# A change to a kernel

A Trainium2 kernel in raw Bass. Each change is traced through the code before it is run; then its result is given, and at the end why.

## The inputs

The reference program's inputs, by name, type and shape:

~~~text
L0_attn_x: float32 [4, 512, 128]
L0_attn_Wq: float32 [128, 128]
L0_attn_bq: float32 [128]
L0_attn_Wk: float32 [2, 128, 128]
L0_attn_bk: float32 [2, 128]
L0_attn_Wv: float32 [2, 128, 128]
L0_attn_bv: float32 [2, 128]
L0_attn_Wo: float32 [128, 128]
L0_attn_bo: float32 [128]
L0_attn_ln_g: float32 [128]
L0_attn_ln_b: float32 [128]
L0_ffn_gate_w: float32 [32, 128]
L0_ffn_gate_bias: float32 [32]
L0_ffn_expert_gate: float32 [32, 64, 128]
L0_ffn_expert_up: float32 [32, 64, 128]
L0_ffn_expert_down: float32 [32, 128, 64]
L0_ffn_shared_gate: float32 [128, 128]
L0_ffn_shared_up: float32 [128, 128]
L0_ffn_shared_down: float32 [128, 128]
L1_attn_W_up: float32 [128, 128]
L1_attn_W_v: float32 [128, 128]
L1_attn_W_proj: float32 [128, 128]
L1_attn_identity: float32 [128]
L1_attn_W_scan_raw: float32 [128, 128]
L1_ffn_gate_w: float32 [8, 128]
L1_ffn_gate_b: float32 [8]
L1_ffn_w1: float32 [8, 128, 512]
L1_ffn_b1: float32 [8, 512]
L1_ffn_w2: float32 [8, 512, 128]
L1_ffn_b2: float32 [8, 128]
~~~

## The kernel

This version passes the check below. Parts that the changes do not touch are left out, as marked.

~~~python
from contextlib import ExitStack
import numpy as np
import concourse.bass as bass
from concourse import mybir
F32 = mybir.dt.float32
BF16 = mybir.dt.bfloat16
F32R = mybir.dt.float32r
ALU = mybir.AluOpType
ACT = mybir.ActivationFunctionType
AX_X = mybir.AxisListType.X
P = 128
B, N = 4, 512
TB = N // P
NT = B * TB
# ... lines 15 to 18 left out
E1, H1 = 8, 512
HC = H1 // P
HEADS, HD = 16, 8
LANES, LD = 4, 32
LEVELS = 9
PAD = N // 2
LN_EPS = 1e-5
RMS_EPS = 1e-8
ROUTED = 2.5
FAR = -2.0 ** 127
# ... lines 29 to 34 stand in the diff
         (4.15415638, -3.08875796, 0.578332236), (3.85835916, -2.88082531, 0.554631634),
         (3.0495984, -2.2849888, 0.487060827), (2.11205594, -1.49383647, 0.400102503),
         (1.87838366, -1.2537545, 0.375375648), (1.87500002, -1.25000002, 0.375000005)]
POLAR_PER_BATCH = len(POLAR) // B
# ... lines 39 to 55 left out
def build(nc, x_d, cols_d, rows_d, gate0_bias_d, gate1_bias_d, attn_w_d, gate0_d, wg_d, wu_d, wd_d,
          scan_raw_d, l1_w_d, gate1_d, w1_d, b1_d, w2_d, b2_d, out_d):
    ctx = ExitStack()
    with ctx:
# ... lines 60 to 64 left out
        used = {0: 0, 1: 0}
# ... lines 66 to 74 left out
        bank = [ctx.enter_context(nc.psum_tensor(f"bank{k}", [P, 512], F32)) for k in range(8)]
# ... lines 76 to 78 left out
        gate1_bias = sb("gate1_bias", [P, E1])
# ... lines 80 to 85 left out
        l1_w = sb("l1_w", [P, 3, P])
        gate1_w = sb("gate1_w", [P, E1])
# ... lines 88 to 90 left out
        b2 = sb("b2", [E1, P])
        ident = sb("ident", [P, P])
# ... lines 93 to 98 left out
        coef = sb("coef", [P, 3 * len(POLAR)])
        x = sb("x", [P, NT, P])
        xn = carve(0, [P, NT, P + 1])
        xnT = sb("xnT", [P, B * N])
# ... lines 103 to 109 left out
        ln_var = sb("ln_var", [P, NT])
# ... lines 111 to 139 left out
        m1 = carve(0, [P, B, 2 * P])
        m1row = carve(0, [P, B, 2 * P])[0:1]
# ... lines 142 to 144 left out
        used[0] = mark
# ... lines 146 to 158 left out
        logits1 = sb("logits1", [P, NT, E1])
        lmax = sb("lmax", [P, NT])
        lsum = sb("lsum", [P, NT])
        lrec = sb("lrec", [P, NT])
        gate1 = sb("gate1", [P, NT, E1])
        xT = carve(1, [P, B, PAD + N])
        x_tok = carve(1, [P, B, TB, P])
        left_tok = carve(1, [P, B, TB, P])
        leftT = carve(1, [P, B, N])
        sumT = carve(1, [P, B, N])
        mark = used[1]
        xn1 = carve(1, [P, NT, P])
        used[1] = mark
        prod = carve(1, [P, 2, TB, LANES, LANES, LD])
        score = carve(1, [P, 2, TB, LANES, LANES])
        v_tok = carve(1, [P, 2, TB, P])
        smax = sb("smax", [P, 2, TB, LANES])
        ssub = carve(1, [P, 2, TB, LANES, LANES])
# ... lines 177 to 182 stand in the diff
        erank = carve(1, [P, NT, E1])
        emask = carve(1, [P, NT, E1])
        probs1 = carve(1, [P, NT, E1])
        used[1] = mark
# ... lines 187 to 198 left out
        gate1T = carve(1, [P, B * N])[0:E1]
        used[1] = mark
# ... lines 201 to 203 left out
        acc = carve(1, [P, NT, P])
        qvT = leftT
        gl1 = z_sq
        S = {}
        def s(name):
            if name not in S:
                S[name] = sem(name)
            return S[name]
        for name in (
            "ld_x0 ld_x1 ld_x2 ld_x3 ld_w1_0 ld_w1_1 ld_w1_2 ld_w1_3 ld_scan ld_small ld_l1 st_out const "
            "polar_const polar_sq_done polar_sum_mm polar_sum_cp polar_r_done polar_x0 ln_stat ln_var_done "
            "ln_pow ln_norm xnT_mm xnT_cp wfold wog_done borow_mm borow_cp gram_mm gram_cp m1_mm m1_cp st_mm "
            "st0_cp st_cp mq_mm mq_cp at_mm at_stat at_var at_pow at_norm atT_mm atT_cp so_mm so_cp logit_mm "
# ... lines 217 to 228 stand in the diff
        @block.sync
        def _(sp):
            xv = x_d.rearrange("b (j p) c -> p b j c", p=P)
            for b in range(B):
# ... lines 233 to 239 left out
            sp.dma_start(wg[:], wg_d).then_inc(s("ld_wg"), 16)
            sp.dma_start(wu[:], wu_d).then_inc(s("ld_wu"), 16)
            sp.dma_start(wd[:], wd_d).then_inc(s("ld_wd"), 16)
            sp.dma_start(l1_w[:], l1_w_d).then_inc(s("ld_l1"), 16)
            sp.dma_start(gate1_w[:], gate1_d).then_inc(s("ld_l1"), 16)
            sp.dma_start(gate1_bias[:], gate1_bias_d.partition_broadcast(P)).then_inc(s("ld_l1"), 16)
            sp.dma_start(b1[:], b1_d).then_inc(s("ld_l1"), 16)
            sp.dma_start(b2[:], b2_d).then_inc(s("ld_l1"), 16)
            for c in range(HC):
                sp.dma_start(w1[:, c], w1_d[0, :, c]).then_inc(s(f"ld_w1_{c}"), 16)
            sp.dma_start(w2[:], w2_d[:, 0]).then_inc(s("ld_w2"), 16)
            with sp.Fori(0, E1 - 1) as e:
                for c in range(HC):
                    sp.wait_ge(s("ffn_up"), e * (B * HC) + (B - 1) * HC + c + 1)
                    sp.dma_start(w1[:, c], w1_d[bass.ds(e + 1, 1), :, c].rearrange("e p h -> (e p) h")).then_inc(s(f"ld_w1_{c}"), 16)
                sp.wait_ge(s("ffn_down"), (e + 1) * B)
                sp.dma_start(w2[:], w2_d[:, bass.ds(e + 1, 1)].rearrange("p e c o -> p (e c) o")).then_inc(s("ld_w2"), 16)
            ov = out_d.rearrange("b (j p) c -> p b j c", p=P)
            for b in range(B):
                sp.wait_ge(s("o_done"), b + 1)
                sp.dma_start(ov[:, b], x[:, b * TB:(b + 1) * TB, :]).then_inc(s("st_out"), 16)
            sp.wait_ge(s("st_out"), 16 * B)
        LD_SMALL, LD_L1 = 16 * 5, 16 * 5
        @block.gpsimd
# ... lines 264 to 289 stand in the diff
            n += 1
            pool.wait_ge(cdone, n)
            g.affine_select(out=hm, in_=hm, compare_op=ALU.is_ge, fill=0.0, base=HD - 1,
                            pattern=[[HD, HEADS], [0, HD]], channel_multiplier=-1).then_inc(cdone, 1)
            n += 1
            for part in range(3):
                v = pair_sel[part * E0:(part + 1) * E0]
                pool.wait_ge(cdone, n)
                g.affine_select(out=v, in_=v, compare_op=ALU.not_equal, fill=1.0, base=0,
# ... lines 299 to 304 stand in the diff
                g.tensor_tensor(xnT_lo[:, part], xnT[:, part], xnT_hi[:, part], ALU.subtract).then_inc(s("xnT_lo_done"), 1)
            for m, (w, loaded) in enumerate(((wg, "ld_wg"), (wu, "ld_wu"))):
                pool.wait_ge(s(loaded), 16)
                g.tensor_copy(wgu_hi[:, m], w[:]).then_inc(s("w_hi_done"), 1)
                pool.wait_ge(s("w_hi_done"), m + 1)
                g.tensor_tensor(wgu_lo[:, m], w[:], wgu_hi[:, m], ALU.subtract).then_inc(s("w_lo_done"), 1)
            pool.wait_ge(s("ld_small"), LD_SMALL)
            pool.wait_ge(cdone, n)
            pool.wait_ge(s("x1_done"), B)
            for b in range(B):
                g.tensor_scalar(xT[:, b, 0:PAD], ones[:, 0:1].broadcast_to([P, PAD]), cols[:, 3:4], 1.0,
                                ALU.mult, ALU.mult).then_inc(s("pad_done"), 1)
            def sum_inputs(k, b):
                pool.wait_ge(s("leftT_cp"), k + 1)
                g.tensor_tensor(sumT[:, b], leftT[:, b], xT[:, b, PAD:PAD + N],
                                ALU.add).then_inc(s("sum_done"), 1)
            def last_product(k, b):
                pool.wait_ge(s("left_tok_cp"), k + 1)
                pool.wait_ge(s("xtok_done"), k + 1)
# ... lines 324 to 327 left out
            def last_mix(k, b):
# ... lines 329 to 343 left out
                g.tensor_tensor(z_r[:, b % 2], z_rs[:, b % 2], inv_lane[:], ALU.mult).then_inc(s("zr_done"), 1)
# ... lines 345 to 351 left out
                g.tensor_tensor(x_tok[:, b], zn[:], left_tok[:, b], ALU.add).then_inc(s("xtok_done"), 1)
            def slot(k, b, this=True, before=True, before2=True, ahead=True):
                if before:
                    halve_mix(k - 1, (b - 1) % B)
                if before2:
                    rms_factor(k - 2, (b - 2) % B)
                    scale_z(k - 2, (b - 2) % B)
                    new_state(k - 2, (b - 2) % B)
                if ahead:
                    sum_inputs(k + 1, (b + 1) % B)
                    last_product(k + 1, (b + 1) % B)
                if this:
                    last_mix(k, b)
# ... lines 365 to 367 left out
            pool.wait_ge(s("const"), CONSTS)
# ... lines 369 to 375 left out
            slot(top * B + 1, 1)
            slot(top * B + 2, 2)
            slot(top * B + 3, 3, ahead=False)
            slot(top * B + 4, 0, this=False, ahead=False)
            slot(top * B + 5, 1, this=False, before=False, ahead=False)
        @block.tensor
        def _(pe):
            def mm(out, lhsT, rhs, start=True, stop=True):
# ... lines 384 to 390 stand in the diff
                pe.wait_ge(s("ln_norm"), b + 1)
                if b == 3:
                    pe.wait_ge(s("polar_sum_cp"), 1)
                for j in range(TB):
                    last = tr(bank[4 + b][:, j * P:(j + 1) * P], xn[:, b * TB + j, 0:P])
                last.then_inc(s("xnT_mm"), 1)
            pe.wait_ge(s("ld_small"), LD_SMALL)
            pe.wait_ge(s("xnT_cp"), B)
# ... lines 399 to 404 stand in the diff
                for j in range(TB):
                    last = mm(bank[b][0:1, 256:256 + P], ones[:, 0:1], xn[:, b * TB + j, 0:P], j == 0, j == TB - 1)
                last.then_inc(s("gram_mm"), 1)
# ... lines 408 to 410 left out
            for b in range(B):
                pe.wait_ge(s("gram_cp"), b + 1)
                mm(bank[4 + b][:, 0:256], gram[:, b, 0:P], wv, True, False)
                mm(bank[4 + b][:, 0:256], srow[:, b], rows[:, 256:512], False, True)
                mm(bank[4 + b][0:1, 256:512], gram[:, b, P:P + 1], wv, True, False)
                last = mm(bank[4 + b][0:1, 256:512], tokens_n[:], rows[:, 256:512], False, True)
                last.then_inc(s("m1_mm"), 1)
            for b in range(B):
                pe.wait_ge(s("m1_cp"), b + 1)
# ... lines 420 to 470 left out
            def down(n, u, third, batch):
# ... lines 472 to 497 left out
            def turn(i):
                for p in turn_positions(i):
# ... lines 500 to 507 left out
                    if u >= 1:
                        sel = pair_sel[:, 2 * (u - 1):2 * u].rearrange("p e i -> p (e i)")
                        mm(bank[4 + k][:], sel, gate0T[:, tokens]).then_inc(s("gb_mm"), 1)
                    if not is_turn(i, -1) or u >= 2:
                        down(n - 2, (u - 2) % UNITS, (p - 2 if p >= 2 else p - 2 + UNITS) % 3, batch)
# ... lines 513 to 517 left out
                turn(i)
            turn(B - 1)
            for u in range(UNITS - 2, UNITS):
# ... lines 521 to 560 stand in the diff
                for j in range(TB):
                    last = tr(bank[0][:, j * P:(j + 1) * P], x_tok[:, b, j])
                last.then_inc(s("state_mm"), 1)
            def left_tokens(k, b):
                pe.wait_ge(s("leftT_cp"), k + 1)
                after(pe, s("prod_done"), k)
                for j in range(TB):
                    last = tr(bank[1][:, j * P:(j + 1) * P], leftT[:, b, j * P:(j + 1) * P])
                last.then_inc(s("left_mm"), 1)
            def values(k, b):
                pe.wait_ge(s("sum_done"), k + 1)
# ... lines 572 to 574 left out
                last.then_inc(s("v_mm"), 1)
            def expert_up(e, blk, c):
                if blk == 0:
                    pe.wait_ge(s(f"ld_w1_{c}"), e * 16 + 16)
                mm(bank[3 + c][:], w1[:, c], xnT[:, blk * N:(blk + 1) * N]).then_inc(s("ffn_up"), 1)
            def expert_down(e, blk, tiles):
                n = e * B + blk
                if 0 in tiles:
                    pe.wait_ge(s("ffn_relu"), (n + 1) * HC)
                    if blk == 0:
                        pe.wait_ge(s("ld_w2"), e * 16 + 16)
                    after(pe, s("ffn_acc"), n * TB)
                for j in tiles:
                    for c in range(HC):
                        last = mm(bank[7][:, j * P:(j + 1) * P], hT[:, c, j * P:(j + 1) * P],
# ... lines 590 to 596 stand in the diff
                    values(k, b)
                if down:
                    expert_down(*down, range(0, TB // 2))
                if ahead:
# ... lines 601 to 606 stand in the diff
            def level(lev, last=False):
# ... lines 608 to 615 stand in the diff
            slot((LEVELS - 1) * B + 1, 1)
            slot((LEVELS - 1) * B + 2, 2)
            slot((LEVELS - 1) * B + 3, 3, ahead=False)
            pe.wait_ge(s("mix_done"), LEVELS * B)
            pe.wait_ge(s("ffn_acc"), E1 * B * TB)
            for b in range(B):
                mm(bank[4 + b][:], l1_w[:, 1], xnT[:, b * N:(b + 1) * N]).then_inc(s("v1_mm"), 1)
            for b in range(B):
                pe.wait_ge(s("xtok_done"), LEVELS * B + b + 1)
                for j in range(TB):
                    last = tr(bank[b][:, j * P:(j + 1) * P], x_tok[:, b, j])
                last.then_inc(s("qT_mm"), 1)
            for b in range(B):
                pe.wait_ge(s("qv_done"), b + 1)
                for j in range(TB):
                    last = mm(bank[b][:, j * P:(j + 1) * P], qvT[:, b, j * P:(j + 1) * P], l1_w[:, 2])
                last.then_inc(s("yp_mm"), 1)
        @block.scalar
        def _(act):
            a = nc.scalar
            def root(out, in_, done, n, slot):
                log = ln_log[:, slot:slot + in_.shape[1]]
                a.activation(log, in_, ACT.Ln).then_inc(s(done), 1)
                act.wait_ge(s(done), 2 * n + 1)
                a.activation(out, log, ACT.Exp, scale=-0.5).then_inc(s(done), 1)
            def norm_roots(var, done, b, which):
                act.wait_ge(s(var), b + 1)
                root(ln_rstd[:, b * TB:(b + 1) * TB], ln_var[:, b * TB:(b + 1) * TB], done, b, which * NT + b * TB)
# ... lines 644 to 654 stand in the diff
                a.copy(xnT_hi[:, b * N:(b + 1) * N], bank[4 + b][:])
                a.copy(xnT[:, b * N:(b + 1) * N], bank[4 + b][:]).then_inc(s("xnT_cp"), 1)
            act.wait_ge(s("logit_mm"), 1)
            a.activation(scores0[:].rearrange("p t e -> p (t e)"), bank[4][:], ACT.Sigmoid).then_inc(s("sig_done"), 1)
            for b in range(B):
# ... lines 660 to 665 stand in the diff
                a.copy(mqrow[:, b], bank[4 + b][0:1, P:2 * P]).then_inc(s("mq_cp"), 1)
            a.preload_act_table_set(EXP_LN)
            for b in range(B):
                norm_roots("at_var", "at_pow", b, 1)
            for b in range(B):
                act.wait_ge(s("g0T_mm"), b + 1)
                a.copy(gate0T[:, b * N:(b + 1) * N], bank[4 + b][:].bitcast(BF16)[0:3 * E0, 0:N]).then_inc(s("g0T_cp"), 1)
            for b in range(B):
                act.wait_ge(s("atT_mm"), b + 1)
                a.copy(attn_nT[:, b * N:(b + 1) * N], bank[4 + b][:]).then_inc(s("atT_cp"), 1)
            for b in range(B):
                act.wait_ge(s("so_mm"), b + 1)
                a.copy(s_tok[:, b * TB:(b + 1) * TB].rearrange("p j c -> p (j c)"), bank[b][:]).then_inc(s("so_cp"), 1)
# ... lines 679 to 689 left out
            turn(-1)
            with act.Fori(0, B - 1) as i:
                turn(i)
# ... lines 693 to 717 stand in the diff
                a.copy(xT[:, b, PAD:PAD + N], bank[0][:]).then_inc(s("xT_cp"), 1)
                act.wait_ge(s("xT_cp"), k + 1)
                a.copy(leftT[:, b], xT[:, b, bass.ds(PAD - (1 << lev), N)]).then_inc(s("leftT_cp"), 1)
            def left_out(k, b):
                act.wait_ge(s("left_mm"), k + 1)
                a.copy(left_tok[:, b].rearrange("p j c -> p (j c)"), bank[1][:]).then_inc(s("left_tok_cp"), 1)
            def values_out(k, b):
                act.wait_ge(s("v_mm"), k + 1)
                a.copy(v_tok[:, b % 2].rearrange("p j c -> p (j c)"), bank[2][:]).then_inc(s("v_cp"), 1)
            def expo(k, b):
                act.wait_ge(s("ssub_done"), k + 1)
                a.activation(sexp[:, b % 2], ssub[:, b % 2], ACT.Exp, scale=float(LD) ** -0.5).then_inc(s("sexp_done"), 1)
            def square(k, b):
                act.wait_ge(s("z_done"), k + 1)
                a.activation(z_sq[:, b % 2], z[:, b % 2], ACT.Square).then_inc(s("zsq_done"), 1)
            def rsqrt(k, b):
                act.wait_ge(s("zms_done"), k + 1)
                a.activation(z_ln[:, b % 2], z_ms[:, b % 2], ACT.Ln).then_inc(s("zln_done"), 1)
                act.wait_ge(s("zln_done"), k + 1)
                a.activation(z_rs[:, b % 2], z_ln[:, b % 2], ACT.Exp, scale=-0.5).then_inc(s("zrs_done"), 1)
            def relu(e, blk, c):
# ... lines 739 to 745 stand in the diff
                    values_out(k, b)
                if ahead:
                    left_out(k + 1, (b + 1) % B)
                if this:
# ... lines 750 to 755 stand in the diff
                        act.wait_ge(s("b1_now_done"), up[0] + 1)
                    relu(*up, 0)
                    relu(*up, 1)
                if before:
                    rsqrt(k - 1, (b - 1) % B)
                if up:
                    relu(*up, 2)
                    relu(*up, 3)
            def level(lev, last=False):
                for j in range(B):
# ... lines 766 to 772 stand in the diff
            top = LEVELS - 1
            slot(top * B + 1, 1, top)
            slot(top * B + 2, 2, top)
            slot(top * B + 3, 3, top, ahead=False)
            slot(top * B + 4, 0, top, this=False, ahead=False)
            for b in range(B):
                act.wait_ge(s("v1_mm"), b + 1)
                a.copy(sumT[:, b], bank[4 + b][:]).then_inc(s("v1_cp"), 1)
            act.wait_ge(s("ffn_acc"), E1 * B * TB)
            for b in range(B):
                a.activation(acc[:, b * TB:(b + 1) * TB], acc[:, b * TB:(b + 1) * TB], ACT.Silu).then_inc(s("gl1_done"), 1)
        @block.vector
        def _(dve):
            v = nc.vector
            tt, ts, stt = v.tensor_tensor, v.tensor_scalar, v.scalar_tensor_tensor
            def layer_norm(b, src_tile, out_tile, stat, var, pow_, norm):
# ... lines 789 to 797 left out
                ts(ln_var[:, t0:t0 + TB], ln_mv[:, t0:t0 + TB, 1], LN_EPS, None, ALU.add).then_inc(s(var), 1)
            def normalise(b, src_tile, out_tile, pow_, norm):
                t0 = b * TB
                dve.wait_ge(s(pow_), 2 * b + 2)
                for j in range(TB):
                    last = ts(out_tile(t0 + j), src_tile(t0 + j), ln_mv[:, t0 + j, 0:1], ln_rstd[:, t0 + j:t0 + j + 1],
                              ALU.subtract, ALU.mult)
                last.then_inc(s(norm), 1)
            for b in range(B):
                dve.wait_ge(s(f"ld_x{b}"), 16)
                layer_norm(b, lambda t: x[:, t], None, "ln_stat", "ln_var_done", None, None)
# ... lines 809 to 836 stand in the diff
            for t in range(NT):
                for gr in range(GROUPS):
                    last = v.max(top8[:, t, gr], choice[:, t, gr * GE:(gr + 1) * GE])
            last.then_inc(s("route0_step"), 1)
            dve.wait_ge(s("route0_step"), 2)
            tt(gscore[:], top8[:, :, :, 0], top8[:, :, :, 1], ALU.add).then_inc(s("route0_step"), 1)
            dve.wait_ge(s("route0_step"), 3)
            for g_ in range(GROUPS):
                me = gscore[:, :, g_:g_ + 1]
# ... lines 846 to 849 left out
            last.then_inc(s("route0_step"), 1)
            dve.wait_ge(s("route0_step"), 4)
            v.tensor_reduce(grank[:], gcmp[:], AX_X, ALU.add).then_inc(s("route0_step"), 1)
            dve.wait_ge(s("route0_step"), 5)
            ts(gmask[:], grank[:], 2.0, None, ALU.is_lt).then_inc(s("route0_step"), 1)
            dve.wait_ge(s("route0_step"), 6)
            tt(masked[:].rearrange("p t (g e) -> p t g e", g=GROUPS), choice[:].rearrange("p t (g e) -> p t g e", g=GROUPS),
               gmask[:].unsqueeze(3).broadcast_to([P, NT, GROUPS, GE]), ALU.mult).then_inc(s("route0_step"), 1)
            dve.wait_ge(s("route0_step"), 7)
            for t in range(NT):
                last = v.max(best8[:, t], masked[:, t])
            last.then_inc(s("route0_step"), 1)
            dve.wait_ge(s("route0_step"), 8)
            for t in range(NT):
                last = v.match_replace(replaced[:, t], best8[:, t], masked[:, t], FAR)
            last.then_inc(s("route0_step"), 1)
            dve.wait_ge(s("route0_step"), 9)
            ts(taken[:], replaced[:], FAR, None, ALU.is_equal).then_inc(s("route0_step"), 1)
            dve.wait_ge(s("route0_step"), 10)
            tt(gate0[:], taken[:], scores0[:], ALU.mult).then_inc(s("route0_step"), 1)
            dve.wait_ge(s("route0_step"), 11)
            v.tensor_reduce(wsum[:], gate0[:], AX_X, ALU.add).then_inc(s("route0_step"), 1)
            dve.wait_ge(s("route0_step"), 12)
            ts(wsum_eps[:], wsum[:], 1e-20, None, ALU.add).then_inc(s("route0_step"), 1)
            dve.wait_ge(s("route0_step"), 13)
            v.reciprocal(wrec[:], wsum_eps[:]).then_inc(s("route0_step"), 1)
            dve.wait_ge(s("route0_step"), 14)
            stt(gate0_rest[:], gate0[:], ROUTED, wrec[:].unsqueeze(2).broadcast_to([P, NT, E0]), ALU.mult, ALU.mult).then_inc(s("route0_step"), 1)
            dve.wait_ge(s("route0_step"), 15)
            v.tensor_copy(gate0_parts[:, :, 0], gate0_rest[:]).then_inc(s("route0_step"), 1)
            dve.wait_ge(s("route0_step"), 16)
            tt(gate0_rest2[:], gate0_rest[:], gate0_parts[:, :, 0], ALU.subtract).then_inc(s("route0_step"), 1)
            dve.wait_ge(s("route0_step"), 17)
# ... lines 883 to 888 stand in the diff
                layer_norm(b, attn_tile, None, "at_stat", "at_var", None, None)
                if b >= 1:
                    normalise(b - 1, attn_tile, lambda t: attn_n[:, t], "at_pow", "at_norm")
            normalise(B - 1, attn_tile, lambda t: attn_n[:, t], "at_pow", "at_norm")
            dve.wait_ge(s("borow_mm"), 1)
            tt(borow[:], bank[4][0:1, 0:P], rows[:, 4 * P:5 * P], ALU.add).then_inc(s("borow_cp"), 1)
            dve.wait_ge(s("polar_const"), 3 * len(POLAR))
            dve.wait_ge(s("polar_x0"), 1)
            def polar_step(i, p):
# ... lines 898 to 903 left out
                if stage == 0:
                    ts(polar_ai[:], ident[:], co(0), None, ALU.mult).then_inc(s("polar_ai_done"), 1)
# ... lines 906 to 908 left out
                    stt(polar_ab[:], polar_gx[:, 0:P], co(1), polar_ai[:], ALU.mult, ALU.add).then_inc(s("polar_ab_done"), 1)
# ... lines 910 to 922 left out
            def turn(i):
                for p in turn_positions(i):
# ... lines 925 to 928 left out
                    if u == 0:
                        after(dve, s("dn_mm"), ring_user(n, p))
                        tt(h0[:, p % 3], silu_g[:, k], bank[2 + k][:], ALU.mult).then_inc(s("h0_done"), 1)
                    else:
                        tt(silu_gu[:, k], silu_g[:, k], bank[2 + k][:], ALU.mult).then_inc(s("gu_done"), 1)
# ... lines 934 to 936 left out
                        tt(h0[:, p % 3], silu_gu[:, k], bank[4 + k][:], ALU.mult).then_inc(s("h0_done"), 1)
# ... lines 938 to 945 left out
            dve.wait_ge(s("x1_done"), B)
            for b in range(B):
                layer_norm(b, lambda t: x[:, t], None, "l1_stat", "l1_var", None, None)
# ... lines 949 to 985 stand in the diff
                right = x_tok[:, b].rearrange("p j (m d) -> p j m d", m=LANES)[:, :, 0:LANES - 1].unsqueeze(2)
                tt(prod[:, b % 2, :, :, 0:LANES - 1], left.broadcast_to([P, TB, LANES, LANES - 1, LD]),
                   right.broadcast_to([P, TB, LANES, LANES - 1, LD]), ALU.mult).then_inc(s("prod_done"), 1)
            def add_lanes(k, b):
                dve.wait_ge(s("mix2_done"), k + 1)
                m = mix2[:, b % 2].rearrange("p j l m d -> p (j l) m d")
                tt(z[:, b % 2].rearrange("p j (l d) -> p (j l) d", l=LANES), m[:, :, 0], m[:, :, 1],
                   ALU.add).then_inc(s("z_done"), 1)
            def scores(k, b):
                dve.wait_ge(s("prod_done"), k + 1)
                dve.wait_ge(s("last_prod"), k + 1)
                v.tensor_reduce(score[:, b % 2], prod[:, b % 2], AX_X, ALU.add).then_inc(s("score_done"), 1)
            def score_max(k, b):
                dve.wait_ge(s("score_done"), k + 1)
                v.tensor_reduce(smax[:, b % 2], score[:, b % 2], AX_X, ALU.max).then_inc(s("smax_done"), 1)
            def softmax_shift(k, b):
                dve.wait_ge(s("smax_done"), k + 1)
                tt(ssub[:, b % 2], score[:, b % 2], smax[:, b % 2].unsqueeze(3).broadcast_to([P, TB, LANES, LANES]),
                   ALU.subtract).then_inc(s("ssub_done"), 1)
            def eps_term(k, b):
                dve.wait_ge(s("ssum_done"), k + 1)
                stt(eps_ss[:, b % 2], ssum[:, b % 2], RMS_EPS, ssum[:, b % 2], ALU.mult, ALU.mult).then_inc(s("epsss_done"), 1)
# ... lines 1008 to 1017 left out
                v.tensor_reduce(ssum[:, b % 2], sexp[:, b % 2], AX_X, ALU.add).then_inc(s("ssum_done"), 1)
# ... lines 1019 to 1026 left out
                    v.tensor_copy(gate1_now[:], gate1[:, :, bass.ds(e, 1)].rearrange("p t e -> p (t e)")).then_inc(s("gate_now_done"), 1)
# ... lines 1028 to 1034 left out
            def slot(k, b, this=True, before=True, summed=None):
                prev = (k - 1, (b - 1) % B)
                if this:
                    products(k, b)
                if before:
                    eps_term(*prev)
                if this:
                    scores(k, b)
                if before:
                    add_lanes(*prev)
                if summed:
                    expert_gates(*summed)
                if this:
                    score_max(k, b)
                if summed:
                    expert_sum(*summed, range(0, 1))
                if this:
                    softmax_shift(k, b)
                if summed:
                    expert_sum(*summed, range(1, TB))
                if before:
                    square_sum(*prev)
                if this:
                    exp_sum(k, b)
                if before:
                    mean_square(*prev)
# ... lines 1061 to 1066 stand in the diff
            for k in range(1, B):
                slot((LEVELS - 1) * B + k, k)
            slot(LEVELS * B, 0, this=False)
            for b in range(B):
                dve.wait_ge(s("v1_cp"), b + 1)
                dve.wait_ge(s("qT_mm"), b + 1)
                tt(qvT[:, b], sumT[:, b], bank[b][:], ALU.mult).then_inc(s("qv_done"), 1)
            for b in range(B):
                dve.wait_ge(s("yp_mm"), b + 1)
                dve.wait_ge(s("gl1_done"), b + 1)
                gb = acc[:, b * TB:(b + 1) * TB].rearrange("p j c -> p (j c)")
                tt(gb, bank[b][:], gb, ALU.mult).then_inc(s("o_mul"), 1)
                dve.wait_ge(s("o_mul"), b + 1)
                xb = x[:, b * TB:(b + 1) * TB].rearrange("p j c -> p (j c)")
                tt(xb, xb, gb, ALU.add).then_inc(s("o_done"), 1)
_OUT_SHAPE = (B, N, P)
def kernel(**inputs):
# ... lines 1084 to 1091 left out
    down = np.concatenate([swap(w["L0_ffn_shared_down"])[None],
# ... lines 1093 to 1121 left out
~~~

## The check

Each version is built for the chip and then run in the instruction-level simulator with its race detector on. The run must end, and the outputs must be finite and agree with the reference within bounds. A version can fail by a data race, a semaphore race, a deadlock, NaN or inf, wrong values, a read of memory that it has not written, or a refusal by the build. The simulator fills memory that was never written with NaN and refuses most reads of bytes that still belong to an earlier tile.

## Change 1, to the kernel above

~~~diff
--- before.py
+++ after.py
@@ -29,6 +29,7 @@
 EXP_LN = "natural_log_exp_and_others"
 SHARED = 29 * 1024
 CONSTS = 17
+IDENT_READY = 3
 POLAR = [(8.51425808, -25.281576, 18.7673094), (4.2570752, -3.16016629, 0.586476766),
          (4.25682787, -3.15999522, 0.586457253), (4.25577537, -3.15926721, 0.586374211),
          (4.25130191, -3.15617245, 0.586021201), (4.23238747, -3.14307812, 0.584527605),
@@ -177,6 +178,7 @@
         sexp = carve(1, [P, 2, TB, LANES, LANES])
         ssum = sb("ssum", [P, 2, TB, LANES])
         mark = used[1]
+        used[1] += 2048
         ecmp = carve(1, [P, NT, E1, E1])
         lsub = carve(1, [P, NT, E1])
         lexp = carve(1, [P, NT, E1])
@@ -217,12 +219,12 @@
             "sig_done parts_done g0T_mm g0T_cp g_mm u_mm gb_mm silu_done gu_done h0_done dn_mm y0_silu y0T_mm "
             "sg_done x1_done polar_ai_done polar_a_mm polar_gx_cp polar_ab_done polar_a2_mm polar_b_done "
             "polar_x_mm polar_x_cp l1_stat l1_var l1_pow l1_norm x1T_mm x1T_cp log1_mm log1_cp lsub_done "
-            "lexp_done gate1_done g1T_mm g1T_cp acc_mm acc_cp up_mm up_cp uptok_mm pad_done state_mm xT_cp "
-            "leftT_cp left_mm left_tok_cp sum_done prod_done last_prod score_done smax_done ssub_done sexp_done "
-            "ssum_done v_mm v_cp mix_done last_mix mix2_done z_done zsq_done zss_done epsss_done zms_done "
-            "zln_done zrs_done zr_done zn_done xtok_done ffn_up ffn_relu ffn_down ffn_acc qT_mm b1_now_done "
-            "gate_now_done v1_mm v1_cp qv_done yp_mm gl1_done o_mul o_done ln_var route0_step route1_step ld_wd "
-            "ld_wg ld_wu w_hi_done w_lo_done xnT_lo_done ld_w2 "
+            "lexp_done gate1_done g1T_mm g1T_cp acc_mm acc_cp uptok_mm pad_done state_mm xT_cp leftT_cp left_mm "
+            "left_tok_cp sum_done prod_done last_prod score_done smax_done ssub_done sexp_done ssum_done v_mm "
+            "v_cp mix_done last_mix mix2_done z_done zsq_done zss_done epsss_done zms_done zln_done zrs_done "
+            "zr_done zn_done xtok_done ffn_up ffn_relu ffn_down ffn_acc qT_mm b1_now_done gate_now_done v1_mm "
+            "v1_cp qv_done yp_mm gl1_done o_mul o_done ln_var route0_step route1_step ld_wd ld_wg ld_wu "
+            "w_hi_done w_lo_done xnT_lo_done ld_w2 "
         ).split():
             s(name)
         block = ctx.enter_context(nc.Block())
@@ -264,26 +266,25 @@
         def _(pool):
             g = nc.gpsimd
             cdone = s("const")
-            n = 0
-            for k, abc in enumerate(POLAR):
-                for m, v in enumerate(abc):
-                    g.memset(coef[:, 3 * k + m:3 * k + m + 1], float(v)).then_inc(s("polar_const"), 1)
             g.memset(ones[:], 1.0).then_inc(cdone, 1)
             g.memset(ident[:], 0.0).then_inc(cdone, 1)
+            n = 2
+            pool.wait_ge(cdone, n)
+            g.affine_select(out=ident[:], in_=ident[:], compare_op=ALU.not_equal, fill=1.0, base=0,
+                            pattern=[[-1, P]], channel_multiplier=1).then_inc(cdone, 1)
+            n += 1
+            assert n == IDENT_READY
             g.memset(tokens_n[:], float(N)).then_inc(cdone, 1)
             g.memset(xn[:, :, P:P + 1], 1.0).then_inc(cdone, 1)
             g.memset(head_mask[:], 1.0).then_inc(cdone, 1)
             g.memset(pair_sel[:], 0.0).then_inc(cdone, 1)
-            n = 6
+            n += 4
             for lane in range(LANES):
                 g.memset(inv_lane[:, :, lane:lane + 1], 1.0 / (1 + lane)).then_inc(cdone, 1)
                 n += 1
             g.memset(gcmp[:], 0.0).then_inc(cdone, 1)
             n += 1
             pool.wait_ge(cdone, n)
-            g.affine_select(out=ident[:], in_=ident[:], compare_op=ALU.not_equal, fill=1.0, base=0,
-                            pattern=[[-1, P]], channel_multiplier=1).then_inc(cdone, 1)
-            n += 1
             hm = head_mask[:].rearrange("p (h d) -> p h d", h=HEADS)
             g.affine_select(out=hm, in_=hm, compare_op=ALU.is_ge, fill=0.0, base=0,
                             pattern=[[-HD, HEADS], [0, HD]], channel_multiplier=1).then_inc(cdone, 1)
@@ -299,6 +300,10 @@
                                 pattern=[[-1, E0], [0, I0]], channel_multiplier=1).then_inc(cdone, 1)
                 n += 1
             assert n == CONSTS
+            pool.wait_ge(cdone, n)
+            for k, abc in enumerate(POLAR):
+                for m, v in enumerate(abc):
+                    g.memset(coef[:, 3 * k + m:3 * k + m + 1], float(v)).then_inc(s("polar_const"), 1)
             for b in range(B):
                 pool.wait_ge(s("xnT_cp"), b + 1)
                 part = slice(b * N, (b + 1) * N)
@@ -384,7 +389,7 @@
                 return nc.tensor.matmul(out, lhsT, rhs, start=start, stop=stop)
             def tr(out, in_, idm=None):
                 return nc.tensor.transpose(out, in_, ident[:] if idm is None else idm)
-            pe.wait_ge(s("const"), CONSTS)
+            pe.wait_ge(s("const"), IDENT_READY)
             pe.wait_ge(s("polar_sq_done"), 1)
             mm(bank[7][:, 0:1], ones[:], polar_col[:]).then_inc(s("polar_sum_mm"), 1)
             for b in range(B):
@@ -399,6 +404,7 @@
             for t in range(NT):
                 last = mm(bank[4][:, t * E0:(t + 1) * E0], xnT[:, t * P:(t + 1) * P], gate0_w[:])
             last.then_inc(s("logit_mm"), 1)
+            pe.wait_ge(s("const"), CONSTS)
             for b in range(B):
                 for j in range(TB):
                     mm(bank[b][:, 0:P + 1], xn[:, b * TB + j, 0:P], xn[:, b * TB + j, :], j == 0, j == TB - 1)
@@ -521,40 +527,34 @@
                 down((B - 1) * UNITS + u, u, (u - HEAD) % 3, B - 1)
             silu_y_tokens(B - 1)
             pe.wait_ge(s("sg_done"), B)
+            pe.wait_ge(s("ld_l1"), LD_L1)
             for b in range(B):
                 pe.wait_ge(s("l1_norm"), b + 1)
                 for j in range(TB):
                     last = tr(bank[4 + b][:, j * P:(j + 1) * P], xn1[:, b * TB + j])
                 last.then_inc(s("x1T_mm"), 1)
-            pe.wait_ge(s("ld_l1"), LD_L1)
-            pe.wait_ge(s("x1T_cp"), B)
-            for t in range(NT):
-                last = mm(bank[0][:, t * E1:(t + 1) * E1], xnT[:, t * P:(t + 1) * P], gate1_w[:])
-            last.then_inc(s("log1_mm"), 1)
-            for b in range(B):
-                mm(bank[4 + b][:], l1_w[:, 0], xnT[:, b * N:(b + 1) * N]).then_inc(s("up_mm"), 1)
-            for b in range(B):
-                if b == 3:
-                    pe.wait_ge(s("xtok_done"), 1)
+                pe.wait_ge(s("x1T_cp"), b + 1)
                 for j in range(TB):
                     t = b * TB + j
-                    last = mm(bank[1 + b % 3][:, j * P:(j + 1) * P], xnT[:, t * P:(t + 1) * P], l1_w[:, 0])
+                    last = mm(bank[b][:, j * P:(j + 1) * P], xnT[:, t * P:(t + 1) * P], l1_w[:, 0])
                 last.then_inc(s("uptok_mm"), 1)
-            for b in range(B):
+            def router_logits():
+                for t in range(NT):
+                    last = mm(bank[7][:, t * E1:(t + 1) * E1], xnT[:, t * P:(t + 1) * P], gate1_w[:])
+                last.then_inc(s("log1_mm"), 1)
+            def gated_biases():
                 pe.wait_ge(s("gate1_done"), 1)
-                pe.wait_ge(s("up_cp"), b + 1)
-                for j in range(TB):
-                    last = tr(bank[4 + b][0:E1, j * P:(j + 1) * P], gate1[:, b * TB + j])
-                last.then_inc(s("g1T_mm"), 1)
-            pe.wait_ge(s("xtok_done"), B)
-            pe.wait_ge(s("log1_cp"), 1)
-            for b in range(B):
-                pe.wait_ge(s("g1T_cp"), b + 1)
-                for j in range(TB):
-                    t = b * TB + j
-                    last = mm(bank[b][:, j * P:(j + 1) * P], gate1T[:, t * P:(t + 1) * P], b2[:])
-                last.then_inc(s("acc_mm"), 1)
-            pe.wait_ge(s("acc_cp"), B)
+                for b in range(B):
+                    for j in range(TB):
+                        last = tr(bank[3 + b][0:E1, j * P:(j + 1) * P], gate1[:, b * TB + j])
+                    last.then_inc(s("g1T_mm"), 1)
+                for b in range(B):
+                    pe.wait_ge(s("g1T_cp"), b + 1)
+                    for j in range(TB):
+                        t = b * TB + j
+                        last = mm(bank[3 + b][:, j * P:(j + 1) * P], gate1T[:, t * P:(t + 1) * P], b2[:])
+                    last.then_inc(s("acc_mm"), 1)
+                pe.wait_ge(s("acc_cp"), B)
             def state_channels(k, b):
                 pe.wait_ge(s("xtok_done"), k + 1)
                 after(pe, s("xT_cp"), k)
@@ -590,7 +590,7 @@
                                   w2[:, c], c == 0, c == HC - 1)
                 if TB - 1 in tiles:
                     last.then_inc(s("ffn_down"), 1)
-            def slot(k, b, this=True, ahead=True, up=None, down=None):
+            def slot(k, b, this=True, ahead=True, up=None, down=None, then=None):
                 if ahead:
                     state_channels(k + 1, (b + 1) % B)
                 if this:
@@ -601,6 +601,8 @@
                     left_tokens(k + 1, (b + 1) % B)
                 if down:
                     expert_down(*down, range(TB // 2, TB))
+                if then:
+                    then()
                 if up:
                     for c in range(HC):
                         expert_up(*up, c)
@@ -608,8 +610,8 @@
                 for j in range(B):
                     up = (lev, j + 1) if j < B - 1 else None if last else (lev + 1, 0)
                     slot(lev * B + (j + 1), (j + 1) % B, up=up, down=(lev, j))
-            slot(-1, B - 1, this=False)
-            slot(0, 0, up=(0, 0))
+            slot(-1, B - 1, this=False, then=router_logits)
+            slot(0, 0, up=(0, 0), then=gated_biases)
             with pe.Fori(0, LEVELS - 2) as lev:
                 level(lev)
             level(LEVELS - 2, last=True)
@@ -644,11 +646,12 @@
             a.preload_act_table_set(EXP_LN)
             act.wait_ge(s("ld_scan"), 16)
             a.activation(polar_sq[:], polar_x[:], ACT.Square, accum_out=polar_col[:]).then_inc(s("polar_sq_done"), 1)
+            norm_roots("ln_var_done", "ln_pow", 0, 0)
             act.wait_ge(s("polar_sum_mm"), 1)
             a.copy(polar_sum[:], bank[7][:, 0:1]).then_inc(s("polar_sum_cp"), 1)
             act.wait_ge(s("polar_sum_cp"), 1)
             root(polar_r[:], polar_sum[:], "polar_r_done", 0, 3 * NT)
-            for b in range(B):
+            for b in range(1, B):
                 norm_roots("ln_var_done", "ln_pow", b, 0)
             for b in range(B):
                 act.wait_ge(s("xnT_mm"), b + 1)
@@ -660,6 +663,10 @@
                 act.wait_ge(s("gram_mm"), b + 1)
                 a.copy(gram[:, b], bank[b][:, 0:P + 1])
                 a.copy(srow[:, b], bank[b][0:1, 256:256 + P]).then_inc(s("gram_cp"), 1)
+            for b in range(B):
+                act.wait_ge(s("m1_mm"), b + 1)
+                a.copy(m1[:, b], bank[4 + b][:, 0:256])
+                a.copy(m1row[:, b], bank[4 + b][0:1, 256:512]).then_inc(s("m1_cp"), 1)
             for b in range(B):
                 act.wait_ge(s("mq_mm"), b + 1)
                 a.copy(mq[:, b], bank[4 + b][:, 0:P])
@@ -693,25 +700,26 @@
             turn(B - 1)
             silu_y(B - 1)
             a.preload_act_table_set(EXP_LN)
-            for b in range(B):
-                norm_roots("l1_var", "l1_pow", b, 2)
-            for b in range(B):
+            def channels_and_scan_input(b):
                 act.wait_ge(s("x1T_mm"), b + 1)
                 a.copy(xnT[:, b * N:(b + 1) * N], bank[4 + b][:]).then_inc(s("x1T_cp"), 1)
-            act.wait_ge(s("lsub_done"), 1)
-            a.activation(lexp[:], lsub[:], ACT.Exp).then_inc(s("lexp_done"), 1)
-            for b in range(B):
-                act.wait_ge(s("up_mm"), b + 1)
-                a.copy(xT[:, b, PAD:PAD + N], bank[4 + b][:]).then_inc(s("up_cp"), 1)
-            for b in range(B):
                 act.wait_ge(s("uptok_mm"), b + 1)
-                a.copy(x_tok[:, b].rearrange("p j c -> p (j c)"), bank[1 + b % 3][:]).then_inc(s("xtok_done"), 1)
-            for b in range(B):
-                act.wait_ge(s("g1T_mm"), b + 1)
-                a.copy(gate1T[:, b * N:(b + 1) * N], bank[4 + b][0:E1, :]).then_inc(s("g1T_cp"), 1)
-            for b in range(B):
-                act.wait_ge(s("acc_mm"), b + 1)
-                a.copy(acc[:, b * TB:(b + 1) * TB].rearrange("p j c -> p (j c)"), bank[b][:]).then_inc(s("acc_cp"), 1)
+                a.copy(x_tok[:, b].rearrange("p j c -> p (j c)"), bank[b][:]).then_inc(s("xtok_done"), 1)
+            norm_roots("l1_var", "l1_pow", 0, 2)
+            for b in range(1, B):
+                norm_roots("l1_var", "l1_pow", b, 2)
+                channels_and_scan_input(b - 1)
+            channels_and_scan_input(B - 1)
+            def router_exp():
+                act.wait_ge(s("lsub_done"), 1)
+                a.activation(lexp[:], lsub[:], ACT.Exp).then_inc(s("lexp_done"), 1)
+            def gates_and_biases_out():
+                for b in range(B):
+                    act.wait_ge(s("g1T_mm"), b + 1)
+                    a.copy(gate1T[:, b * N:(b + 1) * N], bank[3 + b][0:E1, :]).then_inc(s("g1T_cp"), 1)
+                for b in range(B):
+                    act.wait_ge(s("acc_mm"), b + 1)
+                    a.copy(acc[:, b * TB:(b + 1) * TB].rearrange("p j c -> p (j c)"), bank[3 + b][:]).then_inc(s("acc_cp"), 1)
             act.wait_ge(s("pad_done"), B)
             def state_in(k, b, lev):
                 act.wait_ge(s("state_mm"), k + 1)
@@ -739,7 +747,7 @@
                 act.wait_ge(s("ffn_up"), (e * B + blk) * HC + c + 1)
                 after(act, s("ffn_down"), e * B + blk)
                 a.activation(hT[:, c], bank[3 + c][:], ACT.Relu, bias=b1_now[:, c:c + 1]).then_inc(s("ffn_relu"), 1)
-            def slot(k, b, lev_next, this=True, before=True, ahead=True, up=None):
+            def slot(k, b, lev_next, this=True, before=True, ahead=True, up=None, routing=False):
                 if ahead:
                     state_in(k + 1, (b + 1) % B, lev_next)
                 if this:
@@ -750,6 +758,9 @@
                     expo(k, b)
                 if before:
                     square(k - 1, (b - 1) % B)
+                if routing:
+                    router_exp()
+                    gates_and_biases_out()
                 if up:
                     if up[1] == 0:
                         a.copy(b1_now[:], b1[:, bass.ds(up[0], 1)].rearrange("p e c -> p (e c)")).then_inc(s("b1_now_done"), 1)
@@ -766,7 +777,7 @@
                     up = (lev, j + 1) if j < B - 1 else None if last else (lev + 1, 0)
                     slot(lev * B + (j + 1), (j + 1) % B, lev if j < 2 else lev + 1, up=up)
             slot(-1, B - 1, 0, this=False, before=False)
-            slot(0, 0, 0, before=False, up=(0, 0))
+            slot(0, 0, 0, before=False, up=(0, 0), routing=True)
             with act.Fori(0, LEVELS - 2) as lev:
                 level(lev)
             level(LEVELS - 2, last=True)
@@ -809,28 +820,20 @@
                 if b >= 1:
                     normalise(b - 1, lambda t: x[:, t], lambda t: xn[:, t, 0:P], "ln_pow", "ln_norm")
             normalise(B - 1, lambda t: x[:, t], lambda t: xn[:, t, 0:P], "ln_pow", "ln_norm")
-            dve.wait_ge(s("const"), CONSTS)
+            dve.wait_ge(s("const"), IDENT_READY)
             dve.wait_ge(s("ld_small"), LD_SMALL)
             tt(attn_w[:, 0:5], attn_w[:, 0:5], ident[:].unsqueeze(1).broadcast_to([P, 5, P]), ALU.add).then_inc(s("wfold"), 1)
             ts(wo_g[:], attn_w[:, 5], cols[:, 1:2], None, ALU.mult).then_inc(s("wog_done"), 1)
             v.tensor_copy(ident_bf[:], ident[:]).then_inc(s("wog_done"), 1)
             dve.wait_ge(s("polar_r_done"), 2)
             ts(polar_x[:], polar_x[:], polar_r[:], None, ALU.mult).then_inc(s("polar_x0"), 1)
-            def m1_out(b):
-                dve.wait_ge(s("m1_mm"), b + 1)
-                v.tensor_copy(m1[:, b], bank[4 + b][:, 0:256])
-                v.tensor_copy(m1row[:, b], bank[4 + b][0:1, 256:512]).then_inc(s("m1_cp"), 1)
             def state_out(b):
                 dve.wait_ge(s("st_mm"), b + 1)
                 stt(state0[:, b], bank[b][:, 0:P], 1.0 / (N * N), head_mask[:], ALU.mult, ALU.mult).then_inc(s("st0_cp"), 1)
             def state_out2(b):
                 dve.wait_ge(s("st0_cp"), b + 1)
                 tt(state[:, b], state0[:, b], bank[b][:, P:2 * P], ALU.mult).then_inc(s("st_cp"), 1)
-            for b in range(B):
-                m1_out(b)
-            for b in range(B):
-                state_out(b)
-                state_out2(b)
+            dve.wait_ge(s("const"), CONSTS)
             dve.wait_ge(s("sig_done"), 1)
             tt(choice[:], scores0[:], gate0_bias[:].unsqueeze(1).broadcast_to([P, NT, E0]), ALU.add).then_inc(s("route0_step"), 1)
             dve.wait_ge(s("route0_step"), 1)
@@ -883,6 +886,9 @@
             v.tensor_copy(gate0_parts[:, :, 1], gate0_rest2[:]).then_inc(s("route0_step"), 1)
             dve.wait_ge(s("route0_step"), 18)
             tt(gate0_parts[:, :, 2], gate0_rest2[:], gate0_parts[:, :, 1], ALU.subtract).then_inc(s("parts_done"), 1)
+            for b in range(B):
+                state_out(b)
+                state_out2(b)
             attn_tile = lambda t: bank[t // TB][:, (t % TB) * P:(t % TB + 1) * P]
             for b in range(B):
                 dve.wait_ge(s("at_mm"), b + 1)
@@ -949,37 +955,36 @@
                 if b >= 1:
                     normalise(b - 1, lambda t: x[:, t], lambda t: xn1[:, t], "l1_pow", "l1_norm")
             normalise(B - 1, lambda t: x[:, t], lambda t: xn1[:, t], "l1_pow", "l1_norm")
-            dve.wait_ge(s("log1_mm"), 1)
-            tt(logits1[:], bank[0][:, 0:NT * E1].rearrange("p (t e) -> p t e", t=NT),
-               gate1_bias[:].unsqueeze(1).broadcast_to([P, NT, E1]), ALU.add).then_inc(s("log1_cp"), 1)
-            dve.wait_ge(s("log1_cp"), 1)
-            v.tensor_reduce(lmax[:], logits1[:], AX_X, ALU.max).then_inc(s("route1_step"), 1)
-            dve.wait_ge(s("route1_step"), 1)
-            tt(lsub[:], logits1[:], lmax[:].unsqueeze(2).broadcast_to([P, NT, E1]), ALU.subtract).then_inc(s("lsub_done"), 1)
-            v.memset(ecmp[:], 0.0).then_inc(s("route1_step"), 1)
-            dve.wait_ge(s("route1_step"), 2)
-            for e in range(E1):
-                me = logits1[:, :, e:e + 1]
-                if e > 0:
-                    last = tt(ecmp[:, :, e, 0:e], logits1[:, :, 0:e], me.broadcast_to([P, NT, e]), ALU.is_ge)
-                if e < E1 - 1:
-                    last = tt(ecmp[:, :, e, e + 1:], logits1[:, :, e + 1:], me.broadcast_to([P, NT, E1 - 1 - e]), ALU.is_gt)
-            last.then_inc(s("route1_step"), 1)
-            dve.wait_ge(s("route1_step"), 3)
-            v.tensor_reduce(erank[:], ecmp[:], AX_X, ALU.add).then_inc(s("route1_step"), 1)
-            dve.wait_ge(s("lexp_done"), 1)
-            v.tensor_reduce(lsum[:], lexp[:], AX_X, ALU.add).then_inc(s("route1_step"), 1)
-            dve.wait_ge(s("route1_step"), 4)
-            ts(emask[:], erank[:], 2.0, None, ALU.is_lt).then_inc(s("route1_step"), 1)
-            dve.wait_ge(s("route1_step"), 5)
-            v.reciprocal(lrec[:], lsum[:]).then_inc(s("route1_step"), 1)
-            dve.wait_ge(s("route1_step"), 7)
-            tt(probs1[:], lexp[:], lrec[:].unsqueeze(2).broadcast_to([P, NT, E1]), ALU.mult).then_inc(s("route1_step"), 1)
-            dve.wait_ge(s("route1_step"), 8)
-            dve.wait_ge(s("route1_step"), 6)
-            tt(gate1[:], probs1[:], emask[:], ALU.mult).then_inc(s("gate1_done"), 1)
-            dve.wait_ge(s("gate1_done"), 1)
-            dve.wait_ge(s("acc_cp"), B)
+            def routing1():
+                dve.wait_ge(s("log1_mm"), 1)
+                tt(logits1[:], bank[7][:, 0:NT * E1].rearrange("p (t e) -> p t e", t=NT),
+                   gate1_bias[:].unsqueeze(1).broadcast_to([P, NT, E1]), ALU.add).then_inc(s("log1_cp"), 1)
+                dve.wait_ge(s("log1_cp"), 1)
+                v.tensor_reduce(lmax[:], logits1[:], AX_X, ALU.max).then_inc(s("route1_step"), 1)
+                dve.wait_ge(s("route1_step"), 1)
+                tt(lsub[:], logits1[:], lmax[:].unsqueeze(2).broadcast_to([P, NT, E1]), ALU.subtract).then_inc(s("lsub_done"), 1)
+                v.memset(ecmp[:], 0.0).then_inc(s("route1_step"), 1)
+                dve.wait_ge(s("route1_step"), 2)
+                for e in range(E1):
+                    me = logits1[:, :, e:e + 1]
+                    if e > 0:
+                        last = tt(ecmp[:, :, e, 0:e], logits1[:, :, 0:e], me.broadcast_to([P, NT, e]), ALU.is_ge)
+                    if e < E1 - 1:
+                        last = tt(ecmp[:, :, e, e + 1:], logits1[:, :, e + 1:], me.broadcast_to([P, NT, E1 - 1 - e]), ALU.is_gt)
+                last.then_inc(s("route1_step"), 1)
+                dve.wait_ge(s("route1_step"), 3)
+                v.tensor_reduce(erank[:], ecmp[:], AX_X, ALU.add).then_inc(s("route1_step"), 1)
+                dve.wait_ge(s("lexp_done"), 1)
+                v.tensor_reduce(lsum[:], lexp[:], AX_X, ALU.add).then_inc(s("route1_step"), 1)
+                dve.wait_ge(s("route1_step"), 4)
+                ts(emask[:], erank[:], 2.0, None, ALU.is_lt).then_inc(s("route1_step"), 1)
+                dve.wait_ge(s("route1_step"), 5)
+                v.reciprocal(lrec[:], lsum[:]).then_inc(s("route1_step"), 1)
+                dve.wait_ge(s("route1_step"), 7)
+                tt(probs1[:], lexp[:], lrec[:].unsqueeze(2).broadcast_to([P, NT, E1]), ALU.mult).then_inc(s("route1_step"), 1)
+                dve.wait_ge(s("route1_step"), 8)
+                dve.wait_ge(s("route1_step"), 6)
+                tt(gate1[:], probs1[:], emask[:], ALU.mult).then_inc(s("gate1_done"), 1)
             def products(k, b):
                 dve.wait_ge(s("left_tok_cp"), k + 1)
                 left = bank[1][:].rearrange("p (j l d) -> p j l d", j=TB, l=LANES).unsqueeze(3)
@@ -1061,6 +1066,9 @@
                 if this:
                     mix_values(k, b)
             slot(0, 0, before=False)
+            routing1()
+            dve.wait_ge(s("gate1_done"), 1)
+            dve.wait_ge(s("acc_cp"), B)
             with dve.Fori(0, LEVELS - 1) as lev:
                 for j in range(B):
                     slot(lev * B + (j + 1), (j + 1) % B, summed=(lev, j))
~~~

### Trace

1. Hunks in order.
   - `IDENT_READY = 3`.
   - `used[1] += 2048` before `ecmp`, so six routing temporaries move.
   - `up_mm`, `up_cp` leave the semaphore list.
   - Pool: ident first, coef memsets after the constants.
   - PE: early wait 3, `CONSTS` wait moved before gram.
   - PE tail: banks 0-7, `uptok_mm`, router and bias matmuls become callables run in slots -1 and 0.
   - ACT: batch 0's root before the polar copy; m1 copies arrive; l1 phase interleaved; routing moved into slot 0.
   - DVE: m1 copies leave, state work follows route0, `routing1` follows `slot(0, 0)`.

2. Constant count. ones and ident memsets give 2, the wait at 2 precedes the select, the select gives 3. Then 4 memsets make 7, four lanes 11, gcmp 12, two head_mask selects 14, three pair_sel selects 17, which equals `CONSTS`. Could const reach 3 without the select? The third increment is the select's. Each Q7 core starts an instruction only after its share of the one before, and completion needs all eight cores (the Trainium skill's GPSIMD Engine Reference), so the next memset cannot complete first.

3. Readers between 3 and 17. PE uses `ones` and `polar_col` in bank 7, then `ident` and `xn[..., 0:P]`. The memset column `xn[:, :, P:P + 1]` is first read by gram, after `pe.wait_ge(s("const"), CONSTS)`; `tokens_n` is read later still. DVE uses ident for `attn_w` and `ident_bf`; `head_mask` and `gcmp` come after its `CONSTS` wait. coef readers keep `polar_const` at `3 * len(POLAR)`, which still counts every memset.

4. ACT's early root. It needs `ln_var_done` 1, which DVE gives with no polar wait before it; its slots 0-3 in `ln_log` differ from `3 * NT`. Bank 7 is still guarded by `polar_sum_cp` before batch 3's transposes.

5. m1 on ACT. Each batch waits `m1_mm` b+1, reads bank 4+b twice, and the second copy increments. Does one increment cover both copies? ScalarE's queue is strict FIFO, which the Trainium skill states on its PSUM page, so the last copy ends last. The row read `bank[4 + b][0:1, 256:512]` feeds a row-0 view, so partitions match. PE gets to m1 after `gram_cp`, which ACT issues before; ACT then goes to mq, which needs DVE's state.

6. DVE waits `sig_done`, given by ACT before gram, finishes route0 without needing ACT's m1, then runs `state_out`. PE's printed m1 loop needs only `gram_cp`. No cycle shows, even if PE asks for `parts_done` early, since that now comes before the state work. Whether route0's temporaries share region 0 bytes with m1 is in lines 111-144, left out.

7. l1 phase. ACT does root 0, root 1, then `channels_and_scan_input(0)`. DVE does layer_norm 0, layer_norm 1, normalise 0 (needs `l1_pow` 2). PE transposes b=0 to bank 4, waits `x1T_cp` 1, writes bank 0; ACT copies to x_tok. At b=3 ACT root 3 needs only `l1_var` 4, which DVE reaches after normalise(1), needing `l1_pow` 4 from root 1. All waits have an earlier producer. Old bank 0-3 readers on DVE precede `l1_norm`, behind `x1_done` B.

8. Is dropping the up_mm block a missing write of xT? `state_in(0, 0, 0)` writes `xT[:, b, PAD:PAD + N]` from bank 0 before leftT is read, and slot k does so with `state_in(k + 1, ...)` for each later batch. The pad half waits `pad_done` B. Nothing unwritten is read.

9. Scan banks. State transpose 0 writes bank 0 after `xtok_done` 1, which follows ACT's read of it. `left_tokens(0)` writes bank 1 after `leftT_cp` 1; ACT issues all four x_tok copies first. `values(0)` writes bank 2 after `sum_done`, later again. `router_logits` writes bank 7 after PE has met `x1T_cp` 4. Logit rows span 16*8=128 columns, inside one bank.

10. Does xn1 die too early? It is 8192 bytes under prod half 0, also 4*4*4*32*4=8192. `products(0, 0)` waits `left_tok_cp` 1; PE's left transposes come after all xn1 transposes. Pool's last product waits the same semaphore, so both writers follow the readers.

11. Deadlock around slot 0. DVE finishes `slot(0, 0)` with ACT's expo(0) and values_out(0), which precede `router_exp` on ACT. PE's left_tokens(1) needs `leftT_cp` 2 and `prod_done` 1, both already reachable. DVE gets `log1_mm` from PE's slot -1, raises `lsub_done`; ACT raises `lexp_done`; DVE raises `gate1_done`; PE transposes into banks 3-6, ACT copies, PE writes b2 products, ACT gives `acc_cp` 4. PE then enters expert_up and DVE the loop. It closes.

12. Bias banks. Bank 3 last held uptok 3, copied before `leftT_cp` 1. Banks 4-6 were released by `x1T_cp`. The b2 product in bank 3+b waits `g1T_cp` b+1; expert_up reuses banks 3-6 only after `acc_cp` B. Bank 7 logits are read before gate1, and expert_down follows the bias work.

13. Overlay of routing temporaries. From mark+2048, in fp32 elements: ecmp 16*64=1024, then five of 128, ending at mark+3712. Does anything living at the old mark get written while `routing1` runs? Pool can run `halve_mix(0)` then; ACT's square(0) needs `z_done`, which DVE raises only after routing. A risk is thus the placement of Pool's mix2 half 0, by its rearrange 4*4*2*32*4=4096 bytes if fp32. Its declaration and the carves at lines 187-198 are left out; no printed line puts it over the temporaries. gate1T's and acc's mutual placement likewise rests on lines 201-203. gate1T is written after `gate1_done`, when the temporaries are finished.

14. Small remains. `gate1_bias` is read after `log1_mm`, itself behind `ld_l1`. `b1` is read after `gates_and_biases_out`, behind the same wait. The Exp set is preloaded for `router_exp`. `gate1` is stored in its own sb buffer and read by expert_gates after `gate1_done`.

15. Weighing. Every printed order closes. The riskiest new access is the ecmp group written during the scan: Pool's mixing may run beside it, and the 2048-element skip appears meant to separate them, though the deciding carve is hidden. The most probable fault, if any, would be a data race there. For banks, the line `pe.wait_ge(s("acc_cp"), B)` closes the riskiest reuse. The forecast is a pass, with real doubt over the overlay.

Verdict before the run: it passes the check (chance of passing: 64 in 100).

### Result

The version passed the check.

## Why change 1 passed

A near version failed with a data race:

~~~text
RaceCondition: Serialization hazard (Pool instruction with Q7 core 0 writing SBUF partitions 64-79 then Pool instruction with Q7 core 4 writing SBUF partitions 64-79): the earlier instruction is Pool instruction #22 and engine Pool is only synchronized with Pool instructions through #21 when the current instruction issues; two Q7 cores both reading, or both writing, the same 16 SBUF partitions at the same time can corrupt data and hang the Pool engine (seen on trn2 hardware). Make the Pool engine wait for the earlier instruction's completion before it issues the current one.
Earlier instruction:
[cut]
~~~

From that version to this one:

~~~diff
--- before.py
+++ after.py
@@ -301,4 +301,5 @@
                 n += 1
             assert n == CONSTS
+            pool.wait_ge(cdone, n)
             for k, abc in enumerate(POLAR):
                 for m, v in enumerate(abc):
~~~

The place most easily broken is the new position of the `coef` memsets on Pool. Hunk 5 puts them straight after the last `affine_select` into `pair_sel[part * E0:(part + 1) * E0]`, whose start partition is above 0 for later parts. A Q7 core is counted from the operand's start partition, so that select and a memset starting at partition 0 give the same 16 partitions to different cores.

The line `pool.wait_ge(cdone, n)`, with `n` equal to `CONSTS`, makes Pool wait for the last select first. The near version differs only by lacking it. Its message says core 0 then core 4 write partitions 64-79, with Pool synchronised only through #21 when #22 was outstanding. The pair is likely the last `pair_sel` select and the first `coef` memset; the second instruction's text is cut.

The deciding rule comes from the message. The GPSIMD page states the related rule, for an instruction reading what another core wrote.

In the earlier kernel the memsets came first, before any select. After the last select Pool waited on `xnT_cp`, which came only after PE's `pe.wait_ge(s("const"), CONSTS)`. Hunk 6 relaxes that PE wait to `IDENT_READY`; the added Pool wait does not depend on it.

On a chip. No chip run of this version is shown, and a pass in the simulator leaves that open.

The trace in hindsight. None decided the real risk, however. Step 2 counts `const` to 17 and notes that Q7 cores run on independently, and step 3 checks the `coef` readers and `polar_const`, but no step sets the last `pair_sel` select beside the first `coef` memset or cites `pool.wait_ge(cdone, n)` between them.

Step 15 named the routing overlay as the riskiest access. Step 13's doubt over `mix2`, and over `gate1T` and `acc`, rested on left-out carves; the pass shows that the simulator's race detector found no conflict there. Parts of steps 5 and 6, on PE's work after m1, rest on left-out lines too.

To carry over. When Pool instructions are moved behind ones whose operands start at another partition, check for a completion wait between the two wherever different Q7 cores would write the same 16 partitions.
